# A change to a kernel

A Trainium2 kernel in raw Bass for eight cores. Each change is traced through the code before it is run; then its result is given, and at the end why.

## The inputs

From the reference program:

~~~python
kernel_name = 'mk_sandwich_d2_jaxref_1024_06e271'
~~~

The reference program's inputs, by name, type and shape, before any split over the cores:

~~~text
L0_attn_x: float32 [8, 2048, 1024]
L0_attn_W_qkv: float32 [1024, 3072]
L0_attn_b_qkv: float32 [3072]
L0_attn_W_vconv: float32 [1024, 3]
L0_ffn_W1: float32 [4096, 1024]
L0_ffn_b1: float32 [4096]
L0_ffn_W2: float32 [1024, 4096]
L0_ffn_b2: float32 [1024]
L1_attn_basis: float32 [1024, 256]
L1_attn_q_coeffs: float32 [256, 256]
L1_attn_k_coeffs: float32 [256, 256]
L1_attn_v_coeffs: float32 [256, 256]
L1_attn_o_coeffs: float32 [256, 256]
L1_attn_decay_logit: float32 []
L1_attn_out_scale: float32 []
L1_ffn_ln1_w: float32 [1024]
L1_ffn_ln1_b: float32 [1024]
L1_ffn_ln2_w: float32 [1024]
L1_ffn_ln2_b: float32 [1024]
L1_ffn_smha_sim: float32 [1024, 8]
L1_ffn_smha_gates: float32 [8]
L1_ffn_q_proj: float32 [8, 1024, 128]
L1_ffn_k_proj: float32 [8, 1024, 128]
L1_ffn_v_proj: float32 [8, 1024, 128]
L1_ffn_o_proj: float32 [8, 128, 1024]
L1_ffn_moe_sim: float32 [1024, 8]
L1_ffn_moe_gates: float32 [8]
L1_ffn_w1: float32 [8, 1024, 1024]
L1_ffn_w2: float32 [8, 1024, 1024]
~~~

## The kernel

This version passes the check below. Parts that the changes do not touch are left out, as marked.

~~~python
import numpy as np
from contextlib import ExitStack
import concourse.bass as bass
import concourse.mybir as mybir
from concourse.bass_utils import run_bass_kernel_spmd
F32 = mybir.dt.float32
BF16 = mybir.dt.bfloat16
AF = mybir.ActivationFunctionType
ALU = mybir.AluOpType
AX = mybir.AxisListType
T = 2048
D = 1024
NT = T // 128
ND = D // 128
EPS = 1e-5
REG1 = 40960
REG2 = 73728
REG3 = 106496
REG4 = 139264
REG5 = 172032
WS = 204800
INPUT_SPECS = [
# ... lines 23 to 53 left out
    def __init__(self, eng, sem):
        self.eng = eng
        self.sem = sem
        self.n = 0
    def link(self, ins):
        self.n += 1
        ins.then_inc(self.sem, 1)
        self.eng.wait_ge(self.sem, self.n)
def build():
    nc = bass.Bass("TRN2", target_bir_lowering=False)
    inp = {}
    for name, shape in INPUT_SPECS:
        inp[name] = nc.dram_tensor(name, shape, F32, kind="ExternalInput").ap()
    out = nc.dram_tensor("out", [T, D], F32, kind="ExternalOutput").ap()
    w1t_sc = nc.dram_tensor("w1t_sc", [4 * D, D], BF16, kind="Internal").ap()
    w2t_sc = nc.dram_tensor("w2t_sc", [D, 4 * D], BF16, kind="Internal").ap()
    x1_sc = nc.dram_tensor("x1_sc", [T, D], F32, kind="Internal").ap()
    x4_sc = nc.dram_tensor("x4_sc", [T, D], F32, kind="Internal").ap()
    def sem(name):
        return nc.alloc_semaphore(name)
    def sb(name, shape, dtype):
        return nc.alloc_sbuf_tensor(name, shape, dtype)
    def at(name, shape, dtype, offset):
        return nc.alloc_sbuf_tensor_at(name, shape, dtype, offset=offset)
    def ps(scope, name, shape, dtype):
        return scope.enter_context(nc.psum_tensor(name, shape, dtype))
    idbf = sb("idbf", [128, 128], BF16)
# ... lines 81 to 83 left out
    sm = sb("sm", [128, 16], F32)
    ssum = sb("ssum", [128, 2], F32)
    sq_scr = sb("sq_scr", [128, D], F32)
    bqkv_row = sb("bqkv_row", [1, 3 * D], BF16)
    wv_pp = sb("wv_pp", [128, 24], F32)
    asums = sb("asums", [128, 64], F32)
    taus = sb("taus", [128, 4], F32)
    tot_sb = sb("tot_sb", [1, 2], F32)
# ... lines 92 to 95 left out
    b1_pp = sb("b1_pp", [128, 32], F32)
# ... lines 97 to 104 left out
    sim_b = [sb("sim1_b", [128, 64], BF16), sb("sim2_b", [128, 64], BF16)]
# ... lines 106 to 114 left out
    idf32 = sb("idf32", [128, 128], F32)
# ... lines 116 to 119 left out
    a1ln = at("a1ln", [128, D], BF16, REG1 - 4096)
    tmd = at("tmd", [128, D], BF16, REG1 - 2048)
    b2_bc = at("b2_bc", [128, D], F32, REG1 - 4096)
    NSLOT, NSLOT1 = 6, 2
    tw = at("tw", [128, NSLOT * 1024], F32, REG1)
    tw1 = at("tw1", [128, NSLOT1 * 1024], F32, REG5)
    absd = at("absd", [128, 1024], BF16, REG5 + NSLOT1 * 4096)
    thr = at("thr", [128, 1024], F32, REG1 + 24576)
    wtb = [at("wtb%d" % k, [128, 1024], BF16, REG1 + 28672 + 2048 * k) for k in range(2)]
# ... lines 129 to 143 left out
    act_fm = at("act_fm", [128, ND * T], BF16, REG3)
    xt2 = at("xt2", [128, 2 * D], F32, WS)
    tmb = at("tmb", [128, D], BF16, WS + 16384)
    w1c = [at("w1c%d" % k, [128, 8 * 1024], BF16, (REG1, REG2)[k]) for k in range(2)]
    w2c = [at("w2c%d" % k, [128, 8 * 1024], BF16, (REG1, REG2)[k] + 16384) for k in range(2)]
    hf = [at("hf%d" % k, [128, 8 * 512], BF16, WS + 8192 * k) for k in range(2)]
    xr = [at("xr0", [128, D], F32, WS + 16384), sq_scr]
# ... lines 151 to 189 left out
        ps_b0 = ps(z, "ps_b0", [128, 4], F32)
# ... lines 191 to 198 left out
    with ExitStack() as z:
        ps_h = [ps(z, "ps_h%d" % k, [128, 1024], F32) for k in range(2)]
        ps_y = [ps(z, "ps_y%d" % k, [128, 512], F32) for k in range(4)]
# ... lines 202 to 227 left out
    s_fence = sem("fence")
# ... lines 229 to 231 left out
    s_abs = sem("abs_summed")
    s_t = [sem("p2_loaded%d" % k) for k in range(NSLOT)]
    s_wt = sem("ternary_made")
    s_ts = [sem("ternary_stored%d" % k) for k in range(2)]
    s_tsum, s_ttot, s_tscl, s_tbc = sem("tau_sums"), sem("tau_totals"), sem("tau_scaled"), sem("tau_bcast")
# ... lines 237 to 245 left out
        sem(n) for n in ("p_transposed", "p_evicted", "diag_made", "dw_made", "dw_transposed",
                         "dw_evicted", "av_psum", "av_evicted")]
    s_x2 = [sem("xt2_loaded%d" % k) for k in range(2)]
    s_x2add = sem("x2_added")
    s_rows, s_x1 = sem("ffn_biases"), sem("x1_stored")
    s_w1 = [sem("w1t_loaded%d" % k) for k in range(2)]
    s_w2 = [sem("w2t_loaded%d" % k) for k in range(2)]
    s_h, s_hev, s_y, s_yadd = sem("h_psum"), sem("h_gelu"), sem("y_psum"), sem("y_added")
    s_yst, s_yvar, s_yr, s_yb, s_xb, s_x2y = [
        sem(n) for n in ("y_half_stats", "y_var", "y_rstd", "y_shift", "x1_shifted", "x2_made")]
    s_xr = [sem("x1_loaded%d" % k) for k in range(2)]
    s_l1, s_sig, s_cl, s_lnd, s_cb2, s_bc = [
        sem(n) for n in ("l1_loaded", "sigmoids", "decay_clamped", "decay_log", "scal_psum", "scal_bcast")]
# ... lines 259 to 262 left out
        sem(n) for n in ("l1s_psum", "l1s_decayed", "l1s_transposed", "l1s_evicted", "l1r_psum",
                         "l1r_evicted", "l1o_psum", "l1o_evicted")]
    s_x4add, s_x4 = sem("x4_added"), sem("x4_stored")
    s_dcon, s_d0, s_nsq, s_npt, s_nmx, s_nr, s_nb, s_nbe, s_gb, s_d0d = [
        sem(n) for n in ("d_consts", "d_loaded", "sim_squares", "sim_norm_psum", "sim_norm_max", "sim_rnorm",
                         "sim_bcast_psum", "sim_bcast", "gate_bcast_psum", "gate_bcast")]
    s_gps, s_gev, s_gmx, s_grs, s_grelu, s_gexp2, s_grw, s_grt, s_grev = [
        sem(n) for n in ("gate_psum", "gate_evicted", "gate_max", "gate_rnorm", "gate_relu", "gate_exp",
                         "gate_rw", "gate_transposed", "gate_rw_evicted")]
    s_pq, s_bcp, s_bce, s_n1e, s_moa, s_moaev = [
        sem(n) for n in ("proj_loaded", "rw_bcast_psum", "rw_bcast", "n1e_made", "moa_psum", "moa_evicted")]
# ... lines 274 to 276 left out
        sem(n) for n in ("moe_i_psum", "moe_gelu", "moe_scaled", "moe_m_psum", "moe_added")]
# ... lines 278 to 288 left out
    b0_at = [[] for _ in range(NT)]
    todo = list(range(66))
    for i in range(NT):
        for _ in range(6 if i else 3):
            if todo:
                b0_at[i].append(todo.pop(0))
# ... lines 295 to 298 left out
    def outln_ap(i):
        return bass.AP(q_fm, 128 * i, [[ND * T, 128], [T, ND], [1, 128]])
    def sq_like(src):
        if len(src.ap) == 2:
            return sq_scr[:]
        return bass.AP(sq_scr, 0, [[D, 128], [128, ND], [1, 128]])
    def xrow(i):
        return X2[:, i * D:(i + 1) * D]
    def ln_stats_dve(v, ch, n, col, src, f=None):
        m, va, r = st(0, col), st(16, col), st(32, col)
        ax = AX.X if len(src.ap) == 2 else AX.XY
        ins = v.tensor_reduce(m, src, ax, ALU.add)
        if f is not None:
            ins = v.tensor_copy(st(48, col), f)
        ch.link(ins)
        v.wait_ge(s_sq, n + 1)
        v.tensor_reduce(va, sq_like(src), ax, ALU.add).then_inc(s_lnred, 1)
        v.wait_ge(s_lnred, n + 1)
        if f is not None:
            v.tensor_scalar(m, m, st(48, col), 1.0 / D, ALU.mult, ALU.mult)
            ch.link(v.tensor_mul(r, st(48, col), st(48, col)))
            ch.link(v.tensor_scalar(va, va, r, 1.0 / D, ALU.mult, ALU.mult))
        else:
            ch.link(v.tensor_scalar_mul(m, m, 1.0 / D))
            ch.link(v.tensor_scalar_mul(va, va, 1.0 / D))
        ch.link(v.tensor_mul(r, m, m))
        v.tensor_sub(va, va, r).then_inc(s_stat, 1)
    def ln_square_pool(g, n, src):
        if n > 0:
            g.wait_ge(s_lnred, n)
        g.tensor_tensor(sq_like(src), src, src, ALU.mult).then_inc(s_sq, 1)
    def rstd_act(s, ch, stats, c0, c1):
        s.wait_ge(s_stat, stats)
        ch.link(s.activation(lnst[:, 32 + c0:32 + c1], lnst[:, 16 + c0:16 + c1], AF.Ln, bias=eps_t[:, 0:1]))
        s.activation(lnst[:, 32 + c0:32 + c1], lnst[:, 32 + c0:32 + c1], AF.Exp, scale=-0.5).then_inc(s_rstd, 1)
    def st(base, col):
        return lnst[:, base + col:base + col + 1]
    def ln_apply_dve(v, ch, col, src, dst, scaled=False):
        m, r = st(0, col), st(32, col)
        ch.link(v.scalar_tensor_tensor(m, m, -1.0, r, ALU.mult, ALU.mult))
        if scaled:
            ch.link(v.tensor_mul(r, r, st(48, col)))
        return v.tensor_scalar(dst, src, r, m, ALU.mult, ALU.add)
    def transposes_pe(t, n, src, ps_t):
        t.wait_ge(s_app, n + 1)
        if n > 0:
            t.wait_ge(s_trev, n)
        for c in range(ND):
            ins = t.transpose(ps_t[:, c * 128:(c + 1) * 128], src[:, c * 128:(c + 1) * 128], idbf[:])
        ins.then_inc(s_tr, 1)
    def transposes_evict_dve(v, n, i, ps_t, dst):
        v.wait_ge(s_tr, n + 1)
        for c in range(ND):
            ins = v.tensor_copy(dst[:, c * T + i * 128:c * T + (i + 1) * 128], ps_t[:, c * 128:(c + 1) * 128])
        ins.then_inc(s_trev, 1)
    def ln_pass_dve(v, ch, ln0, rs, ap0, src_of, buf, ps_t, dst, with_stats=True):
        if with_stats:
            for i in range(NT):
                ln_stats_dve(v, ch, ln0 + i, i, src_of(i))
        v.wait_ge(s_rstd, rs + 1)
        for i in range(NT):
            if ap0 + i > 0:
                v.wait_ge(s_tr, ap0 + i)
            ln_apply_dve(v, ch, i, src_of(i), buf[:]).then_inc(s_app, 1)
            transposes_evict_dve(v, ap0 + i, i, ps_t, dst)
    def fence(eng, k):
        eng.drain().then_inc(s_fence, 1)
        eng.wait_ge(s_fence, 4 * k)
    def tensor_program(t):
# ... lines 368 to 403 left out
        def scores(i):
            W = 128 * (i + 1)
            for b in range(nblk[i]):
                w0, w1 = b * 512, min(W, b * 512 + 512)
                if i > 0 and b < nblk[i - 1]:
                    t.wait_ge(s_sev, cblk[i - 1] + b + 1)
                for kc in range(ND):
                    ins = t.matmul(ps_s[b][:, 0:w1 - w0], q_fm[:, kc * T + i * 128:kc * T + (i + 1) * 128],
                                   k_fm[:, kc * T + w0:kc * T + w1], start=(kc == 0), stop=(kc == ND - 1))
                ins.then_inc(s_sps, 1)
        scores(0)
        for i in range(NT):
            if i + 1 < NT:
                scores(i + 1)
            if i == 0:
# ... lines 419 to 421 left out
                t.wait_ge(s_tscl, 1)
                t.matmul(ps_b0[:, 2:4], ones_f[:], tot_sb[0:1, 0:2], start=True, stop=True).then_inc(s_tbc, 1)
            t.wait_ge(s_exp, i + 1)
            for bg in range(ngrp[i]):
# ... lines 426 to 451 left out
        for i in range(NT):
            transposes_pe(t, TR_B + i, tmb, ps_tr)
        fence(t, 5)
        def ffn_inner(n):
            c, g_ = n // 4, n % 4
            if g_ == 0:
                t.wait_ge(s_w1[c % 2], 128 * (c // 2 + 1))
            for ipr in range(4):
                k = 4 * n + ipr
                if k >= 2:
                    t.wait_ge(s_hev, 2 * (k - 1))
                for half in range(2):
                    ic = 2 * ipr + half
                    for dc in range(ND):
                        ins = t.matmul(ps_h[ipr % 2][:, half * 512:(half + 1) * 512],
                                       w1c[c % 2][:, dc * 1024 + ic * 128:dc * 1024 + (ic + 1) * 128],
                                       act_fm[:, dc * T + g_ * 512:dc * T + (g_ + 1) * 512],
                                       start=(dc == 0), stop=(dc == ND - 1))
                    ins.then_inc(s_h, 1)
        def ffn_outer(n):
            c, g_ = n // 4, n % 4
            if g_ == 0:
                t.wait_ge(s_w2[c % 2], 128 * (c // 2 + 1))
            t.wait_ge(s_hev, 8 * (n + 1))
            for u in range(4):
                for half in range(2):
                    k = 8 * n + 2 * u + half
                    if k >= 4:
                        t.wait_ge(s_yadd, k - 3)
                    for ic in range(ND):
                        ins = t.matmul(ps_y[k % 4][:], hf[n % 2][:, ic * 512 + u * 128:ic * 512 + (u + 1) * 128],
                                       w2c[c % 2][:, ic * 1024 + half * 512:ic * 1024 + (half + 1) * 512],
                                       start=(ic == 0), stop=(ic == ND - 1))
                    ins.then_inc(s_y, 1)
        ffn_inner(0)
        for n in range(1, 16):
            ffn_inner(n)
            ffn_outer(n - 1)
        ffn_outer(15)
        fence(t, 6)
        t.wait_ge(s_lnd, 1)
        t.matmul(ps_c0[:, 0:1], ones_f[:], scl[0:1, 3:4], start=True, stop=True)
        t.matmul(ps_c0[:, 1:2], ones_f[:], scl[0:1, 1:2], start=True, stop=True).then_inc(s_cb2, 1)
        t.wait_ge(s_l1, 144)
        for n in range(32):
# ... lines 497 to 501 left out
            else:
                x, c, h = (n - 16) // 4, (n - 16) // 2 % 2, n % 2
                src = cf_b[:, x * 512 + c * 256 + h * 128:x * 512 + c * 256 + (h + 1) * 128]
            t.transpose(ps_trC[:, 0:128], src, idbf[:]).then_inc(s_ctr, 1)
        t.wait_ge(s_ctev, 32)
        t.wait_ge(s_bc, 1)
# ... lines 508 to 631 left out
        for g_ in range(4):
# ... lines 633 to 653 left out
        for i in range(NT):
            W = 128 * (i + 1)
# ... lines 656 to 689 left out
        for g_ in range(4):
# ... lines 691 to 740 left out
    def vector_program(v):
        ch = Chain(v, s_dvc)
# ... lines 743 to 761 left out
        for c in range(ND):
# ... lines 763 to 766 left out
            v.scalar_tensor_tensor(cbuf[:, 0:T - 1], vc[:, 1:T], wv_pp[:, c * 3 + 2:c * 3 + 3],
                                   cbuf[:, 0:T - 1], ALU.mult, ALU.add).then_inc(s_cb, 1)
            for half in range(2):
                v.wait_ge(s_ct, 2 * c + half + 1)
# ... lines 771 to 776 left out
        for i in range(NT):
            W = 128 * (i + 1)
# ... lines 779 to 785 left out
            v.wait_ge(s_mask, i + 1)
            v.reduce_max(sm[:, 8:9], S_sb[:, 0:W], AX.X, negate=True).then_inc(s_max, 1)
            for k in b0_at[i]:
                if k == 0:
                    v.wait_ge(s_abs, 64)
                    v.tensor_reduce(sm[:, 9:10], asums[:, 0:32], AX.X, ALU.add)
                    v.tensor_reduce(sm[:, 10:11], asums[:, 32:64], AX.X, ALU.add).then_inc(s_tsum, 1)
                    v.wait_ge(s_ttot, 1)
                    ch.link(v.tensor_scalar_mul(tot_sb[0:1, 0:2], ps_b0[0:1, 0:2], 1.0 / (4096 * D)))
                    v.tensor_scalar(tot_sb[0:1, 0:2], tot_sb[0:1, 0:2], 1e-8, 0.5,
                                    ALU.max, ALU.mult).then_inc(s_tscl, 1)
                    v.wait_ge(s_tbc, 1)
                    v.tensor_copy(taus[:, 0:1], ps_b0[:, 2:3])
                    v.tensor_copy(taus[:, 2:3], ps_b0[:, 3:4])
                    v.tensor_scalar_mul(taus[:, 1:2], ps_b0[:, 2:3], -1.0)
                    ch.link(v.tensor_scalar_mul(taus[:, 3:4], ps_b0[:, 3:4], -1.0))
                elif k >= 2:
                    col = k - 2
                    m, slot = col // 32, col % NSLOT
                    twa = tw[:, slot * 1024:(slot + 1) * 1024]
                    v.wait_ge(s_t[slot], 16 * (col // NSLOT + 1))
                    if col > 0:
                        v.wait_ge(s_wt, col)
                    ch.link(v.tensor_scalar(thr[:], twa, taus[:, 2 * m + 1:2 * m + 2], 1.0, ALU.is_ge, ALU.subtract))
                    if col >= 2:
                        v.wait_ge(s_ts[col % 2], 16 * (col // 2))
                    v.scalar_tensor_tensor(wtb[col % 2][:], twa, taus[:, 2 * m:2 * m + 1], thr[:],
                                           ALU.is_gt, ALU.add).then_inc(s_wt, 1)
# ... lines 814 to 841 left out
        for i in range(NT):
            xa = xt2[:, (i % 2) * D:(i % 2 + 1) * D]
            v.wait_ge(s_x2[i % 2], 16 * (i // 2 + 1))
            v.tensor_add(xrow(i), xa, outln_ap(i)).then_inc(s_x2add, 1)
            v.wait_ge(s_x2add, i + 1)
            ln_stats_dve(v, ch, LN_B + i, i, xrow(i))
        ln_pass_dve(v, ch, LN_B, RS_B, AP_B, xrow, tmb, ps_tr, act_fm, with_stats=False)
        fence(v, 5)
        def y_shift(i):
            o = i % 2
            v.wait_ge(s_yr, i + 1)
            v.scalar_tensor_tensor(brs[:, 3 * o + 2:3 * o + 3], bmv[:, 2 * o:2 * o + 1], -1.0,
                                   brs[:, 3 * o + 1:3 * o + 2], ALU.mult, ALU.mult).then_inc(s_yb, 1)
        def x2_make(i):
            o = i % 2
            v.wait_ge(s_xb, i + 1)
            v.scalar_tensor_tensor(xrow(i), xrow(i), brs[:, 3 * o + 1:3 * o + 2], xr[o][:],
                                   ALU.mult, ALU.add).then_inc(s_x2y, 1)
        v.wait_ge(s_rows, 32)
        v.wait_ge(s_x1, 256)
        for n in range(16):
            c, g_ = n // 4, n % 4
            for u in range(4):
                i = g_ * 4 + u
                o = i % 2
                for half in range(2):
                    k = 8 * n + 2 * u + half
                    dd = X2[:, i * D + half * 512:i * D + (half + 1) * 512]
                    v.wait_ge(s_y, k + 1)
                    if c == 0:
                        v.tensor_add(dd, ps_y[k % 4][:], b2_bc[:, half * 512:(half + 1) * 512]).then_inc(s_yadd, 1)
                    else:
                        v.wait_ge(s_yadd, k - 31)
                        v.tensor_add(dd, dd, ps_y[k % 4][:]).then_inc(s_yadd, 1)
                if c == 3:
                    v.wait_ge(s_yadd, 8 * n + 2 * u + 2)
                    if i >= 2:
                        v.wait_ge(s_x2y, i - 1)
# ... lines 880 to 997 left out
        def affine(wcol):
            v.wait_ge(s_trev, 16 * (4 if wcol == 0 else 5))
            for c in range(ND):
                ch.link(v.tensor_scalar(act_fm[:, c * T:(c + 1) * T], act_fm[:, c * T:(c + 1) * T],
                                        lnw_pp[:, wcol * 8 + c:wcol * 8 + c + 1],
                                        lnw_pp[:, (wcol + 1) * 8 + c:(wcol + 1) * 8 + c + 1], ALU.mult, ALU.add))
# ... lines 1004 to 1038 left out
        for g_ in range(4):
# ... lines 1040 to 1059 left out
        for i in range(NT):
            W = 128 * (i + 1)
# ... lines 1062 to 1084 left out
        for g_ in range(4):
# ... lines 1086 to 1139 left out
    def scalar_program(s):
        ch = Chain(s, s_acc)
        def abs_sum(k):
            slot = k % NSLOT1
            s.wait_ge(s_u[slot], 16 * (k // NSLOT1 + 1))
            if k > 0:
                s.wait_ge(s_abs, k)
            s.activation(absd[:], tw1[:, slot * 1024:(slot + 1) * 1024], AF.Abs,
                         accum_out=asums[:, k:k + 1]).then_inc(s_abs, 1)
        s.wait_ge(s_vconst, 1)
        for k in range(32):
# ... lines 1151 to 1157 left out
        for i in range(NT):
            W = 128 * (i + 1)
# ... lines 1160 to 1167 left out
        rstd_act(s, ch, 48, 0, 16)
        for i in range(NT):
            s.dma_start(out=x1_sc[i * 128:(i + 1) * 128, :], in_=xrow(i)).then_inc(s_x1, 16)
        fence(s, 5)
        s.wait_ge(s_rows, 32)
        def x1_shift(i):
            o = i % 2
            s.wait_ge(s_xr[o], 16 * (i // 2 + 1))
            s.wait_ge(s_yb, i + 1)
            s.activation(xr[o][:], xr[o][:], AF.Identity, bias=brs[:, 3 * o + 2:3 * o + 3]).then_inc(s_xb, 1)
        for n in range(16):
            c, g_ = n // 4, n % 4
            if n >= 2:
                s.wait_ge(s_y, 8 * (n - 1))
            for ic in range(8):
                s.wait_ge(s_h, 8 * n + ic + 1)
                s.activation(hf[n % 2][:, ic * 512:(ic + 1) * 512],
                             ps_h[ic // 2 % 2][:, (ic % 2) * 512:(ic % 2 + 1) * 512], AF.Gelu,
                             bias=b1_pp[:, c * 8 + ic:c * 8 + ic + 1]).then_inc(s_hev, 1)
                if n >= 14 and ic % 2 == 1:
                    x1_shift(4 * (n - 14) + ic // 2)
        for i in range(8, 16):
# ... lines 1190 to 1214 left out
        def gating_act(mi):
            s.wait_ge(s_gmx, mi + 1)
            ch.link(s.activation(glst[:], glst[:], AF.Ln))
            s.activation(glst[:], glst[:], AF.Exp, scale=-0.5).then_inc(s_grs, 1)
            for i in range(NT):
                s.wait_ge(s_grelu, 16 * mi + i + 1)
                s.activation(t8b[:], lgb[:], AF.Exp).then_inc(s_gexp2, 1)
# ... lines 1222 to 1226 left out
        for i in range(NT):
            W = 128 * (i + 1)
# ... lines 1229 to 1242 left out
        for e in range(8):
            for g_ in range(4):
                for ipr in range(4):
# ... lines 1246 to 1248 left out
                    s.activation(scaled[:, ipr * 1024:(ipr + 1) * 1024], ps_i5[ipr % 2][:],
                                 AF.Gelu).then_inc(s_mg, 1)
                    ni += 1
        fence(s, 21)
        rstd_act(s, ch, 144, 0, 16)
    def gpsimd_program(g):
        ch = Chain(g, s_poc)
        g.dma_start(out=bqkv_row[:], in_=inp["L0_attn_b_qkv"]).then_inc(s_pro, 16)
        g.dma_start(out=wv_pp[:].rearrange("p (c k) -> p c k", k=3),
                    in_=inp["L0_attn_W_vconv"].rearrange("(c p) k -> p c k", p=128)).then_inc(s_pro, 16)
        ch.link(g.iota(idbf[:], [[1, 128]], base=0, channel_multiplier=-1, allow_small_or_imprecise_dtypes=True))
        ch.link(g.tensor_single_scalar(idbf[:], idbf[:], 0.0, ALU.is_equal))
        g.tensor_scalar_mul(nidbf[:], idbf[:], -1.0).then_inc(s_gid, 1)
        ch.link(g.memset(mhalf[:], -0.5))
        g.dma_start(out=b1_pp[:], in_=inp["L0_ffn_b1"].rearrange("one (c p) -> p (one c)", p=128),
                    allow_slow_non_contiguous=True).then_inc(s_rows, 16)
        g.dma_start(out=b2_bc[:], in_=inp["L0_ffn_b2"].broadcast_to([128, D])).then_inc(s_rows, 16)
        g.dma_start(out=xstage[:].rearrange("p (i d) -> p i d", i=NT),
                    in_=inp["L0_attn_x"].rearrange("(i p) d -> p i d", p=128)).then_inc(s_xa, 16)
        g.wait_ge(s_xa, 16)
        for i in range(NT):
# ... lines 1270 to 1280 left out
        W1s = w1t_sc.rearrange("(c p) d -> p c d", p=128)
        W2s = w2t_sc.rearrange("(c p) d -> p c d", p=128)
        for i in range(NT):
# ... lines 1284 to 1287 left out
            for k in b0_at[i]:
                if k >= 2:
                    col = k - 2
                    if col < 32:
                        dst = W1s[:, col:col + 1, :]
                    else:
                        c, h = (col - 32) // 4, (col - 32) % 4
                        dst = W2s[:, c:c + 1, h * 1024:(h + 1) * 1024]
                    g.wait_ge(s_wt, col + 1)
                    g.dma_start(out=dst, in_=wtb[col % 2][:].rearrange("p (c d) -> p c d", c=1)
                                ).then_inc(s_ts[col % 2], 16)
# ... lines 1299 to 1301 left out
        for i in range(NT):
            g.wait_ge(s_x2add, i + 1)
            ln_square_pool(g, LN_B + i, xrow(i))
        fence(g, 5)
        for i in range(NT):
# ... lines 1307 to 1311 left out
        fence(g, 6)
        g.dma_start(out=scl[0:1, 0:1], in_=inp["L1_attn_decay_logit"]).then_inc(s_l1, 16)
        g.dma_start(out=scl[0:1, 1:2], in_=inp["L1_attn_out_scale"]).then_inc(s_l1, 16)
        g.dma_start(out=g8s[0:1, 0:8], in_=inp["L1_ffn_smha_gates"]).then_inc(s_l1, 16)
        g.dma_start(out=g8s[0:1, 8:16], in_=inp["L1_ffn_moe_gates"]).then_inc(s_l1, 16)
        g.dma_start(out=basis_b[:].rearrange("p (c b) -> p c b", c=8),
                    in_=inp["L1_attn_basis"].rearrange("(c p) b -> p c b", p=128)).then_inc(s_l1, 16)
        for x, name in enumerate("qkvo"):
            g.dma_start(out=cf_b[:, x * 512:(x + 1) * 512].rearrange("p (c b) -> p c b", c=2),
                        in_=inp["L1_attn_%s_coeffs" % name].rearrange("(c p) b -> p c b", p=128)).then_inc(s_l1, 16)
        g.wait_ge(s_cwev, 26)
        g.iota(dio[:], [[1, 4096]], base=-1920, channel_multiplier=-1,
               allow_small_or_imprecise_dtypes=True).then_inc(s_gio, 1)
        fence(g, 7)
        for i in range(NT):
# ... lines 1327 to 1384 left out
    def sync_program(q):
        W1r = inp["L0_ffn_W1"].rearrange("(c p) d -> p c d", p=128)
        W2r = inp["L0_ffn_W2"].rearrange("(c p) d -> p c d", p=128)
        def wsrc(b):
            if b < 32:
                return W1r[:, b:b + 1, :]
            c, h = (b - 32) // 4, (b - 32) % 4
            return W2r[:, c:c + 1, h * 1024:(h + 1) * 1024]
        for k in range(64):
            slot = k % NSLOT1
            if k >= NSLOT1:
                q.wait_ge(s_abs, k - NSLOT1 + 1)
            q.dma_start(out=tw1[:, slot * 1024:(slot + 1) * 1024].rearrange("p (c d) -> p c d", c=1),
                        in_=wsrc(k)).then_inc(s_u[slot], 16)
        q.wait_ge(s_qev, 96)
        for k in range(64):
            slot = k % NSLOT
            if k >= NSLOT:
                q.wait_ge(s_wt, k - NSLOT + 1)
            q.dma_start(out=tw[:, slot * 1024:(slot + 1) * 1024].rearrange("p (c d) -> p c d", c=1),
                        in_=wsrc(k)).then_inc(s_t[slot], 16)
        q.wait_ge(s_fence, 16)
        for i in range(NT):
            if i >= 2:
                q.wait_ge(s_x2add, i - 1)
            q.dma_start(out=xt2[:, (i % 2) * D:(i % 2 + 1) * D],
                        in_=inp["L0_attn_x"][i * 128:(i + 1) * 128, :]).then_inc(s_x2[i % 2], 16)
        q.wait_ge(s_ts[0], 512)
        q.wait_ge(s_ts[1], 512)
        for c in range(4):
            if c == 1:
                q.wait_ge(s_fence, 20)
            if c >= 2:
                q.wait_ge(s_h, 32 * (c - 1))
            for dc in range(8):
                q.dma_start(out=w1c[c % 2][:, dc * 1024:(dc + 1) * 1024],
                            in_=w1t_sc[c * 1024:(c + 1) * 1024, dc * 128:(dc + 1) * 128],
                            transpose=True).then_inc(s_w1[c % 2], 16)
            if c >= 2:
                q.wait_ge(s_y, 32 * (c - 1))
            for ic in range(8):
                q.dma_start(out=w2c[c % 2][:, ic * 1024:(ic + 1) * 1024],
                            in_=w2t_sc[:, c * 1024 + ic * 128:c * 1024 + (ic + 1) * 128],
                            transpose=True).then_inc(s_w2[c % 2], 16)
        q.wait_ge(s_x1, 256)
        for i in range(NT):
            if i >= 2:
                q.wait_ge(s_x2y, i - 1)
            q.dma_start(out=xr[i % 2][:], in_=x1_sc[i * 128:(i + 1) * 128, :]).then_inc(s_xr[i % 2], 16)
        for i in range(NT):
            q.wait_ge(s_x4add, i + 1)
            q.dma_start(out=x4_sc[i * 128:(i + 1) * 128, :], in_=xrow(i)).then_inc(s_x4, 16)
        q.wait_ge(s_x4, 256)
        q.wait_ge(s_fence, 84)
        for i in range(NT):
            if i >= 2:
# ... lines 1441 to 1459 left out
def shard_inputs(inputs, core):
    m = {}
    for name, shape in INPUT_SPECS:
        v = np.asarray(inputs[name])
        if name == "L0_attn_x":
            v = np.ascontiguousarray(v[core])
        m[name] = np.ascontiguousarray(
            v.astype(np.float32, copy=False).reshape(shape))
    return m
def kernel(**inputs):
    nc = build()
    in_maps = [shard_inputs(inputs, c) for c in range(8)]
    res = run_bass_kernel_spmd(nc, in_maps, core_ids=list(range(8)))
    return np.stack([res.results[c]["out"] for c in range(8)], axis=0)
~~~

## The check

Each version is built for the chip and then run in the instruction-level simulator with its race detector on. The run must end, and the outputs must be finite and agree with the reference within bounds. A version can fail by a data race, a semaphore race, a deadlock, NaN or inf, wrong values, a read of memory that it has not written, or a refusal by the build. The simulator fills memory that was never written with NaN and refuses most reads of bytes that still belong to an earlier tile.

## Change 1, to the kernel above

~~~diff
--- before.py
+++ after.py
@@ -65,8 +65,6 @@
     for name, shape in INPUT_SPECS:
         inp[name] = nc.dram_tensor(name, shape, F32, kind="ExternalInput").ap()
     out = nc.dram_tensor("out", [T, D], F32, kind="ExternalOutput").ap()
-    w1t_sc = nc.dram_tensor("w1t_sc", [4 * D, D], BF16, kind="Internal").ap()
-    w2t_sc = nc.dram_tensor("w2t_sc", [D, 4 * D], BF16, kind="Internal").ap()
     x1_sc = nc.dram_tensor("x1_sc", [T, D], F32, kind="Internal").ap()
     x4_sc = nc.dram_tensor("x4_sc", [T, D], F32, kind="Internal").ap()
     def sem(name):
@@ -102,6 +100,7 @@
     g8s = sb("g8s", [1, 16], F32)
     lnd_pp = sb("lnd_pp", [128, 1], F32)
     osc_pp = sb("osc_pp", [128, 1], F32)
+    a1ln = sb("a1ln", [128, D], BF16)
     sim_b = [sb("sim1_b", [128, 64], BF16), sb("sim2_b", [128, 64], BF16)]
     simsq = sb("simsq", [128, 64], F32)
     rn_pp = sb("rn_pp", [128, 16], F32)
@@ -112,20 +111,18 @@
     t8b = sb("t8b", [128, 8], F32)
     mkb_ = sb("mkb_", [128, 24], F32)
     rw_t = sb("rw_t", [128, 8], BF16)
+    tmd = sb("tmd", [128, D], BF16)
     idf32 = sb("idf32", [128, 128], F32)
     sel8 = sb("sel8", [8, 8 * 128], BF16)
     nrm8 = sb("nrm8", [1, 16], F32)
     lgall = sb("lgall", [128, 128], F32)
     glst = sb("glst", [128, 16], F32)
-    a1ln = at("a1ln", [128, D], BF16, REG1 - 4096)
-    tmd = at("tmd", [128, D], BF16, REG1 - 2048)
-    b2_bc = at("b2_bc", [128, D], F32, REG1 - 4096)
-    NSLOT, NSLOT1 = 6, 2
-    tw = at("tw", [128, NSLOT * 1024], F32, REG1)
+    NSLOT, NSLOT1 = 3, 2
+    tw = at("tw", [128, NSLOT * 1024], F32, REG1 + 16384)
     tw1 = at("tw1", [128, NSLOT1 * 1024], F32, REG5)
     absd = at("absd", [128, 1024], BF16, REG5 + NSLOT1 * 4096)
-    thr = at("thr", [128, 1024], F32, REG1 + 24576)
-    wtb = [at("wtb%d" % k, [128, 1024], BF16, REG1 + 28672 + 2048 * k) for k in range(2)]
+    thr = at("thr", [128, 1024], BF16, REG1 + 28672)
+    wtb = [at("wtb%d" % k, [128, 1024], BF16, (REG1 + 30720, WS + 18432)[k]) for k in range(2)]
     q_fm = at("q_fm", [128, ND * T], BF16, REG2)
     k_fm = at("k_fm", [128, ND * T], BF16, REG3)
     v_fm = at("v_fm", [128, ND * T], BF16, REG4)
@@ -144,10 +141,11 @@
     act_fm = at("act_fm", [128, ND * T], BF16, REG3)
     xt2 = at("xt2", [128, 2 * D], F32, WS)
     tmb = at("tmb", [128, D], BF16, WS + 16384)
-    w1c = [at("w1c%d" % k, [128, 8 * 1024], BF16, (REG1, REG2)[k]) for k in range(2)]
-    w2c = [at("w2c%d" % k, [128, 8 * 1024], BF16, (REG1, REG2)[k] + 16384) for k in range(2)]
-    hf = [at("hf%d" % k, [128, 8 * 512], BF16, WS + 8192 * k) for k in range(2)]
-    xr = [at("xr0", [128, D], F32, WS + 16384), sq_scr]
+    w1c = [at("w1c%d" % k, [128, 8 * 512], BF16, (REG1, REG2)[k]) for k in range(2)]
+    w2c = [at("w2c%d" % k, [128, 4 * 1024], BF16, (REG1, REG2)[k] + 8192) for k in range(2)]
+    hf = [at("hf%d" % k, [128, 4 * 512], BF16, REG2 + 16384 + 4096 * k) for k in range(2)]
+    xr = [at("xr%d" % k, [128, D], F32, REG2 + 24576 + 4096 * k) for k in range(2)]
+    b2_bc = at("b2_bc", [128, D], F32, WS)
     basis_b = at("basis_b", [128, 8 * 256], BF16, REG1)
     cf_b = at("cf_b", [128, 4 * 2 * 256], BF16, REG1 + 4096)
     basisT = at("basisT", [128, 2 * 1024], BF16, REG1 + 8192)
@@ -197,8 +195,9 @@
             ps_at = ps(y, "ps_at", [128, 1024], BF16)
             ps_o = ps(y, "ps_o", [128, 1024], F32)
     with ExitStack() as z:
-        ps_h = [ps(z, "ps_h%d" % k, [128, 1024], F32) for k in range(2)]
-        ps_y = [ps(z, "ps_y%d" % k, [128, 512], F32) for k in range(4)]
+        ps_h = [ps(z, "ps_h%d" % k, [128, 512], F32) for k in range(4)]
+        ps_y = [ps(z, "ps_y%d" % k, [128, 512], F32) for k in range(3)]
+        ps_w = ps(z, "ps_w", [128, 1024], BF16)
     with ExitStack() as z:
         ps_c0 = ps(z, "ps_c0", [128, 1024], F32)
         ps_c1 = ps(z, "ps_c1", [128, 1024], F32)
@@ -231,8 +230,7 @@
     s_u = [sem("p1_loaded%d" % k) for k in range(NSLOT1)]
     s_abs = sem("abs_summed")
     s_t = [sem("p2_loaded%d" % k) for k in range(NSLOT)]
-    s_wt = sem("ternary_made")
-    s_ts = [sem("ternary_stored%d" % k) for k in range(2)]
+    s_wt, s_wtr, s_wev = sem("ternary_made"), sem("ternary_transposed"), sem("ternary_evicted")
     s_tsum, s_ttot, s_tscl, s_tbc = sem("tau_sums"), sem("tau_totals"), sem("tau_scaled"), sem("tau_bcast")
     s_sq, s_lnred, s_lnsrc = sem("ln_squares"), sem("ln_reduced"), sem("ln_source")
     s_stat, s_rstd = sem("ln_stats_done"), sem("ln_rstd")
@@ -248,8 +246,6 @@
     s_x2 = [sem("xt2_loaded%d" % k) for k in range(2)]
     s_x2add = sem("x2_added")
     s_rows, s_x1 = sem("ffn_biases"), sem("x1_stored")
-    s_w1 = [sem("w1t_loaded%d" % k) for k in range(2)]
-    s_w2 = [sem("w2t_loaded%d" % k) for k in range(2)]
     s_h, s_hev, s_y, s_yadd = sem("h_psum"), sem("h_gelu"), sem("y_psum"), sem("y_added")
     s_yst, s_yvar, s_yr, s_yb, s_xb, s_x2y = [
         sem(n) for n in ("y_half_stats", "y_var", "y_rstd", "y_shift", "x1_shifted", "x2_made")]
@@ -286,12 +282,6 @@
     c1blk = [sum(n1blk[:i]) for i in range(NT + 1)]
     n1grp = [(16 - 4 * (i // 4) + 7) // 8 for i in range(NT)]
     c1grp = [sum(n1grp[:i]) for i in range(NT + 1)]
-    b0_at = [[] for _ in range(NT)]
-    todo = list(range(66))
-    for i in range(NT):
-        for _ in range(6 if i else 3):
-            if todo:
-                b0_at[i].append(todo.pop(0))
     LN_A, LN_O, LN_B, LN_C, LN_C4, LN_X4, LN_1, LN_2, LN_F = [16 * k for k in range(9)]
     RS_A, RS_O, RS_B, RS_C, RS_C4, RS_X4, RS_1, RS_2, RS_F = 0, 1, 2, 3, 4, 6, 7, 8, 9
     TR_A, TR_B, TR_C, TR_1, TR_2 = [16 * k for k in range(5)]
@@ -304,6 +294,15 @@
         return bass.AP(sq_scr, 0, [[D, 128], [128, ND], [1, 128]])
     def xrow(i):
         return X2[:, i * D:(i + 1) * D]
+    def wt_dst(j):
+        c, r = j // 8, j % 8
+        if r < 4:
+            return bass.AP(w1c[c % 2], r * 128, [[4096, 128], [512, 8], [1, 128]])
+        return bass.AP(w2c[c % 2], (r - 4) * 256, [[4096, 128], [128, 2], [1024, 4], [1, 128]])
+    def wt_src(j):
+        if j % 8 < 4:
+            return ps_w[:]
+        return bass.AP(ps_w, 0, [[1024, 128], [512, 2], [128, 4], [1, 128]])
     def ln_stats_dve(v, ch, n, col, src, f=None):
         m, va, r = st(0, col), st(16, col), st(32, col)
         ax = AX.X if len(src.ap) == 2 else AX.XY
@@ -449,45 +448,53 @@
                 ins = t.matmul(ps_o[:, hs], B_sb[:], D_sb[:, hs], start=False, stop=True)
             ins.then_inc(s_o, 1)
         fence(t, 4)
+        def wt_transposes(j):
+            t.wait_ge(s_wt, j + 1)
+            if j > 0:
+                t.wait_ge(s_wev, j)
+            for b in range(8):
+                ins = t.transpose(ps_w[:, b * 128:(b + 1) * 128], wtb[j % 2][:, b * 128:(b + 1) * 128], idbf[:])
+            ins.then_inc(s_wtr, 1)
+        for j in range(8):
+            wt_transposes(j)
         for i in range(NT):
             transposes_pe(t, TR_B + i, tmb, ps_tr)
         fence(t, 5)
         def ffn_inner(n):
             c, g_ = n // 4, n % 4
             if g_ == 0:
-                t.wait_ge(s_w1[c % 2], 128 * (c // 2 + 1))
-            for ipr in range(4):
-                k = 4 * n + ipr
-                if k >= 2:
-                    t.wait_ge(s_hev, 2 * (k - 1))
-                for half in range(2):
-                    ic = 2 * ipr + half
-                    for dc in range(ND):
-                        ins = t.matmul(ps_h[ipr % 2][:, half * 512:(half + 1) * 512],
-                                       w1c[c % 2][:, dc * 1024 + ic * 128:dc * 1024 + (ic + 1) * 128],
-                                       act_fm[:, dc * T + g_ * 512:dc * T + (g_ + 1) * 512],
-                                       start=(dc == 0), stop=(dc == ND - 1))
-                    ins.then_inc(s_h, 1)
+                t.wait_ge(s_wev, 8 * c + 4)
+            for ic in range(4):
+                k = 4 * n + ic
+                if k >= 4:
+                    t.wait_ge(s_hev, k - 3)
+                for dc in range(ND):
+                    ins = t.matmul(ps_h[ic][:], w1c[c % 2][:, dc * 512 + ic * 128:dc * 512 + (ic + 1) * 128],
+                                   act_fm[:, dc * T + g_ * 512:dc * T + (g_ + 1) * 512],
+                                   start=(dc == 0), stop=(dc == ND - 1))
+                ins.then_inc(s_h, 1)
         def ffn_outer(n):
             c, g_ = n // 4, n % 4
             if g_ == 0:
-                t.wait_ge(s_w2[c % 2], 128 * (c // 2 + 1))
-            t.wait_ge(s_hev, 8 * (n + 1))
+                t.wait_ge(s_wev, 8 * c + 8)
+            t.wait_ge(s_hev, 4 * (n + 1))
             for u in range(4):
                 for half in range(2):
                     k = 8 * n + 2 * u + half
-                    if k >= 4:
-                        t.wait_ge(s_yadd, k - 3)
-                    for ic in range(ND):
-                        ins = t.matmul(ps_y[k % 4][:], hf[n % 2][:, ic * 512 + u * 128:ic * 512 + (u + 1) * 128],
+                    if k >= 3:
+                        t.wait_ge(s_yadd, k - 2)
+                    for ic in range(4):
+                        ins = t.matmul(ps_y[k % 3][:], hf[n % 2][:, ic * 512 + u * 128:ic * 512 + (u + 1) * 128],
                                        w2c[c % 2][:, ic * 1024 + half * 512:ic * 1024 + (half + 1) * 512],
-                                       start=(ic == 0), stop=(ic == ND - 1))
+                                       start=(ic == 0), stop=(ic == 3))
                     ins.then_inc(s_y, 1)
+                if u % 2 == 1 and n < 28:
+                    wt_transposes(8 + 2 * n + u // 2)
         ffn_inner(0)
-        for n in range(1, 16):
+        for n in range(1, 32):
             ffn_inner(n)
             ffn_outer(n - 1)
-        ffn_outer(15)
+        ffn_outer(31)
         fence(t, 6)
         t.wait_ge(s_lnd, 1)
         t.matmul(ps_c0[:, 0:1], ones_f[:], scl[0:1, 3:4], start=True, stop=True)
@@ -785,32 +792,19 @@
             v.wait_ge(s_sev, cblk[i + 1])
             v.wait_ge(s_mask, i + 1)
             v.reduce_max(sm[:, 8:9], S_sb[:, 0:W], AX.X, negate=True).then_inc(s_max, 1)
-            for k in b0_at[i]:
-                if k == 0:
-                    v.wait_ge(s_abs, 64)
-                    v.tensor_reduce(sm[:, 9:10], asums[:, 0:32], AX.X, ALU.add)
-                    v.tensor_reduce(sm[:, 10:11], asums[:, 32:64], AX.X, ALU.add).then_inc(s_tsum, 1)
-                    v.wait_ge(s_ttot, 1)
-                    ch.link(v.tensor_scalar_mul(tot_sb[0:1, 0:2], ps_b0[0:1, 0:2], 1.0 / (4096 * D)))
-                    v.tensor_scalar(tot_sb[0:1, 0:2], tot_sb[0:1, 0:2], 1e-8, 0.5,
-                                    ALU.max, ALU.mult).then_inc(s_tscl, 1)
-                    v.wait_ge(s_tbc, 1)
-                    v.tensor_copy(taus[:, 0:1], ps_b0[:, 2:3])
-                    v.tensor_copy(taus[:, 2:3], ps_b0[:, 3:4])
-                    v.tensor_scalar_mul(taus[:, 1:2], ps_b0[:, 2:3], -1.0)
-                    ch.link(v.tensor_scalar_mul(taus[:, 3:4], ps_b0[:, 3:4], -1.0))
-                elif k >= 2:
-                    col = k - 2
-                    m, slot = col // 32, col % NSLOT
-                    twa = tw[:, slot * 1024:(slot + 1) * 1024]
-                    v.wait_ge(s_t[slot], 16 * (col // NSLOT + 1))
-                    if col > 0:
-                        v.wait_ge(s_wt, col)
-                    ch.link(v.tensor_scalar(thr[:], twa, taus[:, 2 * m + 1:2 * m + 2], 1.0, ALU.is_ge, ALU.subtract))
-                    if col >= 2:
-                        v.wait_ge(s_ts[col % 2], 16 * (col // 2))
-                    v.scalar_tensor_tensor(wtb[col % 2][:], twa, taus[:, 2 * m:2 * m + 1], thr[:],
-                                           ALU.is_gt, ALU.add).then_inc(s_wt, 1)
+            if i == 0:
+                v.wait_ge(s_abs, 64)
+                v.tensor_reduce(sm[:, 9:10], asums[:, 0:32], AX.X, ALU.add)
+                v.tensor_reduce(sm[:, 10:11], asums[:, 32:64], AX.X, ALU.add).then_inc(s_tsum, 1)
+                v.wait_ge(s_ttot, 1)
+                ch.link(v.tensor_scalar_mul(tot_sb[0:1, 0:2], ps_b0[0:1, 0:2], 1.0 / (4096 * D)))
+                v.tensor_scalar(tot_sb[0:1, 0:2], tot_sb[0:1, 0:2], 1e-8, 0.5,
+                                ALU.max, ALU.mult).then_inc(s_tscl, 1)
+                v.wait_ge(s_tbc, 1)
+                v.tensor_copy(taus[:, 0:1], ps_b0[:, 2:3])
+                v.tensor_copy(taus[:, 2:3], ps_b0[:, 3:4])
+                v.tensor_scalar_mul(taus[:, 1:2], ps_b0[:, 2:3], -1.0)
+                ch.link(v.tensor_scalar_mul(taus[:, 3:4], ps_b0[:, 3:4], -1.0))
             for bg in range(ngrp[i]):
                 j0, j1 = bg * 8, min(i + 1, bg * 8 + 8)
                 v.wait_ge(s_at, cgrp[i] + bg + 1)
@@ -839,6 +833,19 @@
         for i in range(NT):
             ln_apply_dve(v, ch, i, outln_ap(i), outln_ap(i), scaled=True)
         fence(v, 4)
+        def ternary(j):
+            m, slot = (0 if j % 8 < 4 else 1), j % NSLOT
+            twa = tw[:, slot * 1024:(slot + 1) * 1024]
+            v.wait_ge(s_t[slot], 16 * (j // NSLOT + 1))
+            if j > 0:
+                v.wait_ge(s_wt, j)
+            ch.link(v.tensor_scalar(thr[:], twa, taus[:, 2 * m + 1:2 * m + 2], 1.0, ALU.is_ge, ALU.subtract))
+            if j >= 2:
+                v.wait_ge(s_wtr, j - 1)
+            v.scalar_tensor_tensor(wtb[j % 2][:], twa, taus[:, 2 * m:2 * m + 1], thr[:],
+                                   ALU.is_gt, ALU.add).then_inc(s_wt, 1)
+        for j in range(8):
+            ternary(j)
         for i in range(NT):
             xa = xt2[:, (i % 2) * D:(i % 2 + 1) * D]
             v.wait_ge(s_x2[i % 2], 16 * (i // 2 + 1))
@@ -859,7 +866,7 @@
                                    ALU.mult, ALU.add).then_inc(s_x2y, 1)
         v.wait_ge(s_rows, 32)
         v.wait_ge(s_x1, 256)
-        for n in range(16):
+        for n in range(32):
             c, g_ = n // 4, n % 4
             for u in range(4):
                 i = g_ * 4 + u
@@ -869,11 +876,13 @@
                     dd = X2[:, i * D + half * 512:i * D + (half + 1) * 512]
                     v.wait_ge(s_y, k + 1)
                     if c == 0:
-                        v.tensor_add(dd, ps_y[k % 4][:], b2_bc[:, half * 512:(half + 1) * 512]).then_inc(s_yadd, 1)
+                        v.tensor_add(dd, ps_y[k % 3][:], b2_bc[:, half * 512:(half + 1) * 512]).then_inc(s_yadd, 1)
                     else:
                         v.wait_ge(s_yadd, k - 31)
-                        v.tensor_add(dd, dd, ps_y[k % 4][:]).then_inc(s_yadd, 1)
-                if c == 3:
+                        v.tensor_add(dd, dd, ps_y[k % 3][:]).then_inc(s_yadd, 1)
+                if u % 2 == 0 and n < 28:
+                    ternary(8 + 2 * n + u // 2)
+                if c == 7:
                     v.wait_ge(s_yadd, 8 * n + 2 * u + 2)
                     if i >= 2:
                         v.wait_ge(s_x2y, i - 1)
@@ -1165,6 +1174,11 @@
                          accum_out=ssum[:, 0:1]).then_inc(s_exp, 1)
         rstd_act(s, ch, 32, 0, 16)
         fence(s, 4)
+        def wt_evict(j):
+            s.wait_ge(s_wtr, j + 1)
+            s.activation(wt_dst(j), wt_src(j), AF.Identity).then_inc(s_wev, 1)
+        for j in range(8):
+            wt_evict(j)
         rstd_act(s, ch, 48, 0, 16)
         for i in range(NT):
             s.dma_start(out=x1_sc[i * 128:(i + 1) * 128, :], in_=xrow(i)).then_inc(s_x1, 16)
@@ -1175,17 +1189,19 @@
             s.wait_ge(s_xr[o], 16 * (i // 2 + 1))
             s.wait_ge(s_yb, i + 1)
             s.activation(xr[o][:], xr[o][:], AF.Identity, bias=brs[:, 3 * o + 2:3 * o + 3]).then_inc(s_xb, 1)
-        for n in range(16):
+        for n in range(32):
             c, g_ = n // 4, n % 4
             if n >= 2:
                 s.wait_ge(s_y, 8 * (n - 1))
-            for ic in range(8):
-                s.wait_ge(s_h, 8 * n + ic + 1)
-                s.activation(hf[n % 2][:, ic * 512:(ic + 1) * 512],
-                             ps_h[ic // 2 % 2][:, (ic % 2) * 512:(ic % 2 + 1) * 512], AF.Gelu,
-                             bias=b1_pp[:, c * 8 + ic:c * 8 + ic + 1]).then_inc(s_hev, 1)
-                if n >= 14 and ic % 2 == 1:
-                    x1_shift(4 * (n - 14) + ic // 2)
+            for ic in range(4):
+                s.wait_ge(s_h, 4 * n + ic + 1)
+                s.activation(hf[n % 2][:, ic * 512:(ic + 1) * 512], ps_h[ic][:], AF.Gelu,
+                             bias=b1_pp[:, c * 4 + ic:c * 4 + ic + 1]).then_inc(s_hev, 1)
+                if n >= 30:
+                    x1_shift(4 * (n - 30) + ic)
+            if 1 <= n <= 28:
+                wt_evict(8 + 2 * (n - 1))
+                wt_evict(9 + 2 * (n - 1))
         for i in range(8, 16):
             x1_shift(i)
         fence(s, 6)
@@ -1262,7 +1278,6 @@
         ch.link(g.memset(mhalf[:], -0.5))
         g.dma_start(out=b1_pp[:], in_=inp["L0_ffn_b1"].rearrange("one (c p) -> p (one c)", p=128),
                     allow_slow_non_contiguous=True).then_inc(s_rows, 16)
-        g.dma_start(out=b2_bc[:], in_=inp["L0_ffn_b2"].broadcast_to([128, D])).then_inc(s_rows, 16)
         g.dma_start(out=xstage[:].rearrange("p (i d) -> p i d", i=NT),
                     in_=inp["L0_attn_x"].rearrange("(i p) d -> p i d", p=128)).then_inc(s_xa, 16)
         g.wait_ge(s_xa, 16)
@@ -1278,31 +1293,26 @@
                         in_=Wq[:, :, grp * 512:(grp + 1) * 512]).then_inc(s_w[grp % 2], 16)
         fence(g, 2)
         fence(g, 3)
-        W1s = w1t_sc.rearrange("(c p) d -> p c d", p=128)
-        W2s = w2t_sc.rearrange("(c p) d -> p c d", p=128)
         for i in range(NT):
             g.wait_ge(s_sev, cblk[i + 1])
             blk = S_sb[:, i * 128:(i + 1) * 128]
             g.affine_select(blk, blk, [[-1, 128]], ALU.is_ge, -1e30, base=0,
                             channel_multiplier=1).then_inc(s_mask, 1)
-            for k in b0_at[i]:
-                if k >= 2:
-                    col = k - 2
-                    if col < 32:
-                        dst = W1s[:, col:col + 1, :]
-                    else:
-                        c, h = (col - 32) // 4, (col - 32) % 4
-                        dst = W2s[:, c:c + 1, h * 1024:(h + 1) * 1024]
-                    g.wait_ge(s_wt, col + 1)
-                    g.dma_start(out=dst, in_=wtb[col % 2][:].rearrange("p (c d) -> p c d", c=1)
-                                ).then_inc(s_ts[col % 2], 16)
             g.wait_ge(s_oev, i + 1)
             ln_square_pool(g, LN_O + i, outln_ap(i))
         fence(g, 4)
+        def x_load(i):
+            g.dma_start(out=xt2[:, (i % 2) * D:(i % 2 + 1) * D],
+                        in_=inp["L0_attn_x"][i * 128:(i + 1) * 128, :]).then_inc(s_x2[i % 2], 16)
+        x_load(0)
+        x_load(1)
         for i in range(NT):
             g.wait_ge(s_x2add, i + 1)
+            if i + 2 < NT:
+                x_load(i + 2)
             ln_square_pool(g, LN_B + i, xrow(i))
         fence(g, 5)
+        g.dma_start(out=b2_bc[:], in_=inp["L0_ffn_b2"].broadcast_to([128, D])).then_inc(s_rows, 16)
         for i in range(NT):
             o = i % 2
             g.wait_ge(s_yvar, i + 1)
@@ -1397,35 +1407,20 @@
             q.dma_start(out=tw1[:, slot * 1024:(slot + 1) * 1024].rearrange("p (c d) -> p c d", c=1),
                         in_=wsrc(k)).then_inc(s_u[slot], 16)
         q.wait_ge(s_qev, 96)
-        for k in range(64):
-            slot = k % NSLOT
-            if k >= NSLOT:
-                q.wait_ge(s_wt, k - NSLOT + 1)
-            q.dma_start(out=tw[:, slot * 1024:(slot + 1) * 1024].rearrange("p (c d) -> p c d", c=1),
-                        in_=wsrc(k)).then_inc(s_t[slot], 16)
-        q.wait_ge(s_fence, 16)
-        for i in range(NT):
-            if i >= 2:
-                q.wait_ge(s_x2add, i - 1)
-            q.dma_start(out=xt2[:, (i % 2) * D:(i % 2 + 1) * D],
-                        in_=inp["L0_attn_x"][i * 128:(i + 1) * 128, :]).then_inc(s_x2[i % 2], 16)
-        q.wait_ge(s_ts[0], 512)
-        q.wait_ge(s_ts[1], 512)
-        for c in range(4):
-            if c == 1:
-                q.wait_ge(s_fence, 20)
-            if c >= 2:
-                q.wait_ge(s_h, 32 * (c - 1))
-            for dc in range(8):
-                q.dma_start(out=w1c[c % 2][:, dc * 1024:(dc + 1) * 1024],
-                            in_=w1t_sc[c * 1024:(c + 1) * 1024, dc * 128:(dc + 1) * 128],
-                            transpose=True).then_inc(s_w1[c % 2], 16)
-            if c >= 2:
-                q.wait_ge(s_y, 32 * (c - 1))
-            for ic in range(8):
-                q.dma_start(out=w2c[c % 2][:, ic * 1024:(ic + 1) * 1024],
-                            in_=w2t_sc[:, c * 1024 + ic * 128:c * 1024 + (ic + 1) * 128],
-                            transpose=True).then_inc(s_w2[c % 2], 16)
+        def wt_load(j):
+            c, r = j // 8, j % 8
+            dst = tw[:, (j % NSLOT) * 1024:(j % NSLOT + 1) * 1024]
+            if r < 4:
+                f = (4 * c + r) * 128
+                q.dma_start(out=dst, in_=inp["L0_ffn_W1"][f:f + 128, :]).then_inc(s_t[j % NSLOT], 16)
+            else:
+                q.dma_start(out=dst.rearrange("p (two f) -> p two f", two=2),
+                            in_=inp["L0_ffn_W2"][(r - 4) * 256:(r - 3) * 256, c * 512:(c + 1) * 512].rearrange(
+                                "(two p) f -> p two f", p=128)).then_inc(s_t[j % NSLOT], 16)
+        for j in range(64):
+            if j >= NSLOT:
+                q.wait_ge(s_wt, j - NSLOT + 1)
+            wt_load(j)
         q.wait_ge(s_x1, 256)
         for i in range(NT):
             if i >= 2:
~~~

### Trace

1. Hunks in order.
- DRAM scratch w1t_sc/w2t_sc goes. a1ln and tmd become plain allocations. tw shrinks to 3 slots at REG1+16384, thr becomes BF16 at REG1+28672, wtb moves to REG1+30720 and WS+18432.
- w1c/w2c are halved (8192 B each), hf and xr move into REG2, b2_bc goes to WS.
- PSUM: ps_h 4x[128,512], ps_y 3, new ps_w.
- Semaphores: s_ts, s_w1, s_w2 out; s_wtr, s_wev in. b0_at goes; wt_dst/wt_src are new.
- PE: wt_transposes, and 32 FFN steps of 4 hidden blocks. DVE: ternary. ACT: wt_evict. Pool: x_load and a later b2_bc load. SP: wt_load.

2. SBUF map. w1c[0] spans REG1..+8192, w2c[0] ..+16384, tw ..+28672, thr ..+30720, wtb[0] ..+32768 = REG2. In REG2: w1c[1] 0..8192, w2c[1] ..16384, hf ..24576, xr ..32768 = REG3. At WS: xt2 0..8192, tmb 16384..18432, wtb[1] 18432..20480, ending at 225280 of 229376. The plain allocations grow by 2048+2048. They take the 4096 B below REG1 that a1ln/tmd held before, so the end stays at or below REG1 if the old layout did not overlap.

3. PSUM. ps_h takes 4 banks, ps_y 3, ps_w 1024x2 B = one bank: 8 in all. Can ps_w, used right after fence 4, share a bank with ps_tr while evict(7) is reading? PE's `transposes_pe` waits s_app, which follows DVE's s_rstd wait. ACT issues `rstd_act(s, ch, 48, 0, 16)` after `wt_evict(7)`, and the Trainium skill states that ScalarE is strict FIFO; the first rstd activation is itself waited on. An order exists even in that case.

4. Geometry, W1. j=1: rows 128..255 go to a tw slot; block b is transposed to [d, hidden] in ps_w[:, b*128..]; the destination offset is b*512 + 128. ffn_inner reads `dc * 512 + ic * 128` with dc=b, ic=1, and bias column c*4+ic. These agree. W2, j=5: rows 256..511, split as (two p); block b = two*4+fb; the destination is 256 + two*128 + fb*1024. ffn_outer reads `ic * 1024 + half * 512`, so ic=fb and the columns are the output d. These agree. Partition steps 4096 equal both rows of w1c and w2c.

5. Operand legality. For r<4 the source is `ps_w[:]` (1024 flat) and the destination is [8,128]. Is the shape difference refused? `v.tensor_add(xrow(i), xa, outln_ap(i))` already mixes a flat row with [8,128] in printed passing code, though on another instruction; a refusal by activation is not shown. ACT reading bf16 from PSUM is allowed. thr holds 0 or -1, exact in bf16, and the ternary sum is exact too; m picks tau 0 for W1 and 1 for W2.

6. Prologue. ternary(0) waits s_t[0]>=16; ternary(2) waits s_wtr>=1 before rewriting wtb[0]; transposes(1) waits s_wt>=2 and s_wev>=1; evict(1) waits s_wtr>=2. Eight such trips feed forward in one order on all three engines. SP load j=3 waits s_wt>=1, so slot 0 has been read; j=63 waits s_wt>=61, meaning ternary(60), the same slot 0. The semaphore threshold 16*(j//3+1) matches its slot.

7. Steady state, deadlock question. PE order: inner(0), inner(1), outer(0). In outer(0), after u=1, transposes(8) needs s_wt>=9; DVE runs ternary(8) after y 0 and 1, already issued. transposes(9) needs s_wev>=9; ACT evicts 8 after its n=1 gelus, which need only inner(1). ACT n=2 waits s_y>=8, that is outer(0). No cycle. Middle: inner(4) waits s_wev>=12; evict(11) is at ACT n=2, from outer(1). outer(4) waits 16; evicts 14 and 15 are at n=4, from outer(3) and after inner(4). Last: transposes(63) is in outer(27), evict at n=28; outer(28) waits 64, after inner(29).

8. Overwrites. evict(16) rewrites w1c[0] at ACT n=5, after s_h>=24, so inner(3) has finished. evict(20) rewrites w2c[0] at n=7, after s_y>=48, so outer(3) has finished. evict(8) writes REG2 only after fence 5, when the outln reads of q_fm are over. hf at n waits s_y>=8(n-1), so outer(n-2) is done.

9. PSUM reuse. ps_h[ic]: k waits s_hev>=k-3, covering k-4. ps_y[k%3]: k waits s_yadd>=k-2, covering k-3. `s_yadd, k - 31` still covers k-32, because each step still makes 8 y halves. DVE uses the same k%3.

10. Tail. x1_shift(0..3) sits at ACT n=30, after s_y>=232, so outer(28) is done. x1_shift(4..7) is at n=31; outer(29) waits only s_hev>=120 plus DVE adds. DVE i=4 waits s_x2y>=3, needing shift(2) at ACT n=30, which needs only inner(30), issued before outer(29). No cycle appears in the printed lines; the remainder of the c==7 block is left out.

11. xr loads lost the fence-5 wait that stood upstream in SP. The question is q_fm still being read at REG2+24576. SP waits `s_x1, 256`; ACT issues those stores after s_stat>=48, which DVE posts after `v.wait_ge(s_x2add, i + 1)` for i=15. All outln reads have therefore completed.

12. xt2 and b2_bc. x_load(0) and (1) follow fence 4; x_load(i+2) follows s_x2add>=i+1, so its slot is free and the previous load of that semaphore was waited on. b2_bc overwrites xt2 after fence 5; DVE and ACT both wait s_rows>=32 before using the biases. s_ts waits went with their DRAM stores.

13. Early tw bytes. SP now fills REG1+24576..28672 right after s_qev>=96, where formerly thr was written by DVE later. Whatever lived there during the QKV and vconv phases is in left-out lines (129 to 143), so this cannot be closed or called a fault. The lower slots were already filled at this moment.

14. Weighing. No certain fault is found. The riskiest new access is the weight eviction into a buffer PE was using, closed by `s.wait_ge(s_h, 4 * n + ic + 1)` and `s.wait_ge(s_y, 8 * (n - 1))`. The residual doubts are the early slot-2 load over unseen buffers (a race) and the mixed-shape activation. The forecast is a pass.

Verdict before the run: it passes the check (chance of passing: 80 in 100).

### Result

The version deadlocked.

~~~text
DeadlockException: Deadlock detected!
simulate(): machine quiescent with 5 timeline(s) still parked — deadlock:
  Core 0: PE waits for DVE, DVE waits for ACT, ACT waits for PE.
  Core 0: PE is stuck at I-5543 (EventSemaphore, just before kernel.py:487): y_added (Sem157) is 228 and must be >= 229. DVE I-17292 (TensorTensor, kernel.py:882) would add 1, but comes 4 instructions after I-17288, where DVE is stuck; 27 more instructions would add to it.
  Core 0: DVE is stuck at I-17288 (EventSemaphore, just before kernel.py:865): x1_shifted (Sem162) is 0 and must be >= 1. ACT I-24176 (Activation, kernel.py:1191) would add 1, but comes 5 instructions after I-24171, where ACT is stuck; 15 more instructions would add to it.
  Core 0: ACT is stuck at I-24171 (EventSemaphore, just before kernel.py:1198): y_psum (Sem156) is 231 and must be >= 232. PE I-5547 (Matmult, kernel.py:487) would add 1, but comes 4 instructions after I-5543, where PE is stuck; 24 more instructions would add to it.
  Core 0: SP is stuck at I-25648 (EventSemaphore, just before kernel.py:1428): x2_made (Sem163) is 0 and must be >= 1. DVE I-17289 (TensorScalarPtr, kernel.py:865) would add 1, but comes 1 instruction after I-17288, where DVE is stuck; 15 more instructions would add to it.
  Core 0: PL is stuck at I-24982 (EventSemaphore, just before kernel.py:1319): y_var (Sem159) is 2 and must be >= 3. DVE I-17301 (BNStatsAggregate, kernel.py:894) would add 1, but comes 13 instructions after I-17288, where DVE is stuck; 13 more instructions would add to it.
~~~

## Trying a fix

PE waits for y_added 229 before k=231, the last half of ffn_outer(28). DVE has made 228 adds, so it is past i=1 and waits in x2_make(0) for x1_shifted 1. ACT would make that shift at n=30, but first waits for y_psum 232, which only k=231 supplies. The change to `ps_y[k % 3]` set this off: with four buffers the last half needed only the adds through i=1; with three it needs the first add of i=2, queued behind x2_make(0). ffn_outer(29) repeats it: k=239 needs y_added 237, likely behind x2_make(4), while x1_shift(4) follows ACT's wait for 240. A repair must issue shifts 0 and 4 before those waits. PSUM is full, so a fourth ps_y is unavailable; the wait itself, which covers hf, stays.

~~~diff
--- before.py
+++ after.py
@@ -1192,4 +1192,6 @@
         for n in range(32):
             c, g_ = n // 4, n % 4
+            if n >= 30:
+                x1_shift(4 * (n - 30))
             if n >= 2:
                 s.wait_ge(s_y, 8 * (n - 1))
@@ -1198,5 +1200,5 @@
                 s.activation(hf[n % 2][:, ic * 512:(ic + 1) * 512], ps_h[ic][:], AF.Gelu,
                              bias=b1_pp[:, c * 4 + ic:c * 4 + ic + 1]).then_inc(s_hev, 1)
-                if n >= 30:
+                if n >= 30 and ic > 0:
                     x1_shift(4 * (n - 30) + ic)
             if 1 <= n <= 28:
~~~

Shift 0 needs only the statistics from the first halves of ffn_outer(28), and shift 4 those of ffn_outer(29); both steps' hidden blocks are already evicted. DVE can then supply adds 229 and 237, and PE finishes both steps. Each shift still runs once and in order, with its own load and bias waits. The left-out placement of y_shift and faults after fence 6 are the remaining risks; a pass is likely. Chance of passing: 87 in 100.

The patched version passed the check.

The run confirms that the cycle is gone and the check passes; no chip run was made. The patch cures the fault. At n=30 and n=31 ACT now takes shifts 0 and 4, with their waits for loads and `s_yb`, before that step's `s_y` wait and gelus. The try's "must" was too strict: moving `x2_make(0)` and `x2_make(4)` on DVE behind the first add of tiles 2 and 6 would also break these two cycles, though that was not run. The deadlock showed only shift 0, and moving shift 4 was not tested alone. The calls of `x2_make(4)` and `y_shift` stand in left-out lines, so the try's account of shift 4 and of the statistics is inferred.

## Why change 1 failed

A wait must not stand ahead of work on its own engine that the awaited count needs. The rule follows from the code and the message. Before the change ACT n=14 waited for 104, PE at k=103 needed 100 adds, and two tiles gave exactly 96+4=100. A chip would hang as well; the Trainium skill's page on debugging hangs names unsatisfiable semaphore waits as a cause.

The trace in hindsight. Step 10 went wrong. It wrote that shift(2) at ACT n=30 "needs only inner(30)", although the same step had quoted s_y>=232. It used that wait as proof that outer(28) is done, without asking whether outer(28) could finish without a shift. It tested i=4 and outer(29), not i=0 and outer(28).

The printed code bounds the place of the call, and the message settles it. In the printed lines only `x2_make` raises s_x2y, and DVE at i=2 waits `s_x2y, i - 1` = 1 at the head of its c==7 block, after that tile's adds. So `x2_make(0)` is queued before that wait, and the message puts it ahead of the tile's first add. Step 10's close spoke of the printed lines alone; the cycle runs through the left-out part that it named.

Step 9 recounted the `ps_y` waits correctly, but only as reuse, never as lost run-ahead. Step 14's "No certain fault is found" fell with step 10. The doubts it kept, the early slot-2 load and the mixed-shape activation, did not stop the patched version, which differs from the failing one only in the shift schedule.

To carry over. When a change cuts the number of rotating buffers, recount every cross-engine wait that relied on the producer's run-ahead. At each trip of the tail, check that each awaited count can be reached without the work queued behind the wait.
